# A change to a kernel

A Trainium2 kernel in raw Bass. Each change is traced through the code before it is run; then its result is given, and at the end why.

## The inputs

The reference program's inputs, by name, type and shape:

~~~text
x: float32 [64, 32, 128]
ctx_1024: float32 [64, 257, 128]
mask_Bx1xSxS2_ik1: int32 [64, 1, 32, 257]
L0_xattn_Wq: float32 [128, 128]
L0_xattn_bq: float32 [128]
L0_xattn_Wk: float32 [128, 128]
L0_xattn_bk: float32 [128]
L0_xattn_Wv: float32 [128, 128]
L0_xattn_bv: float32 [128]
L0_xattn_Wo: float32 [128, 128]
L0_xattn_bo: float32 [128]
L0_attn_Wqkv: float32 [128, 384]
L0_attn_bqkv: float32 [384]
L0_attn_W1p: float32 [128, 64]
L0_attn_W2p: float32 [128, 64]
L0_attn_plucker_scale: float32 [16]
L0_attn_Wout: float32 [128, 128]
L0_attn_bout: float32 [128]
L0_ffn_gate_w: float32 [8, 128]
L0_ffn_w13_weight: float32 [8, 512, 128]
L0_ffn_w2_weight: float32 [8, 128, 256]
L1_xattn_W_q: float32 [128, 128]
L1_xattn_b_q: float32 [128]
L1_xattn_W_k: float32 [128, 128]
L1_xattn_b_k: float32 [128]
L1_xattn_W_v: float32 [128, 128]
L1_xattn_b_v: float32 [128]
L1_xattn_W_o: float32 [128, 128]
L1_xattn_b_o: float32 [128]
L1_attn_W1: float32 [128, 384]
L1_attn_b1: float32 [384]
L1_attn_W2: float32 [128, 128]
L1_attn_b2: float32 [128]
L1_ffn_W_router: float32 [128, 8]
L1_ffn_b_router: float32 [8]
L1_ffn_W1: float32 [8, 128, 512]
L1_ffn_b1: float32 [8, 512]
L1_ffn_W2: float32 [8, 512, 128]
L1_ffn_b2: float32 [8, 128]
~~~

## The kernel

This version passes the check below. Parts that the changes do not touch are left out, as marked.

~~~python
from contextlib import ExitStack
import concourse.bass as bass
from concourse import mybir
F32 = mybir.dt.float32
I32 = mybir.dt.int32
ALU = mybir.AluOpType
ACT = mybir.ActivationFunctionType
X = mybir.AxisListType.X
B, S, SK, D = 64, 32, 257, 128
H, DH = 16, 8
GB = 4
NG = B // GB
J = 4
NGR = H // J
U = GB * NGR
KM = 256
E_N = 8
# ... lines 18 to 21 left out
STREAMS = 2
SLOTS = 6
TH = 4
CONST = {}
# ... lines 26 to 32 stand in the diff
BCOL = {n: k for k, n in enumerate(("bq0", "bk0", "bv0", "bq1", "bk1", "bv1",
# ... lines 34 to 70 stand in the diff
def banks_of(kind, l, m):
    return BANKS.get(kind, 1 if kind in FILLS else 0) if kind != "pv" or m == 0 else 0
def group_tasks():
    tasks, needs, last = {}, {}, {}
    def add(kind, l, m, *after, **others):
        before = None
        for e, dur in step_parts(kind, l, m):
            t = (kind, l, m, e)
            tasks[t] = dur
            needs[t] = [before] if before else list(after)
            needs[t] += others.get(("pe", "dve", "act", "pool")[e], [])
            if (kind, l, e) in last:
                needs[t].append(last[kind, l, e])
            last[kind, l, e] = t
            before = t
        return before
# ... lines 87 to 93 left out
    for l in range(2):
# ... lines 95 to 109 left out
        add("sel", l, 0, ("soft", l, U - 1, VACT))
        add("rT", l, 0, ("sel", l, 0, POOL))
        for m in range(2):
# ... lines 113 to 119 stand in the diff
                    add("linesN", 0, 0, ("lines", 0, 0, POOL))
# ... lines 121 to 133 stand in the diff
        if l == 0:
            add("groups", 0, 0, ("route", 0, 0, VACT))
# ... lines 136 to 161 left out
    for t, more in same_turn.items():
        needs[t] += more
    return tasks, needs, again
def list_schedule(n, eng, occ, ndep, dep, dlag, nfol, fol, nbank, frees, frees_k, prio, eager, reach, start, begin, slots):
    left = [0] * n
    at = [0.0] * n
# ... lines 168 to 172 left out
        at[x] = begin
# ... lines 174 to 176 left out
    bank_free = [begin] * 8
    held = 1.0e9
    last = begin
    for _ in range(n):
# ... lines 181 to 217 left out
        t = best_t + occ[x]
        free[pick_e] = t
# ... lines 220 to 226 stand in the diff
            for d in range(ndep[y]):
                if dep[y][d] == x and t + dlag[y][d] > at[y]:
# ... lines 229 to 233 left out
def problem():
    tasks, needs, again = group_tasks()
# ... lines 236 to 252 left out
    for x, mine in enumerate(dep):
        if len(mine) != left[x]:
# ... lines 255 to 269 stand in the diff
    return names, tasks, needs, eng, occ, dep, dlag, fol, nbank, frees, frees_k
def chains(tasks, needs):
    follow = {t: [] for t in tasks}
    for t, before in needs.items():
# ... lines 274 to 284 left out
    names, tasks, needs, eng, occ, dep, dlag, fol, nbank, frees, frees_k = problem()
# ... lines 286 to 288 left out
    start, slots = [0.0] * n, [[0] * NGR for _ in range(n)]
    list_schedule(n, eng, occ, [len(d) for d in dep], dep, dlag, [len(f) for f in fol], fol, nbank, frees, frees_k, prio,
                  EAGER, REACH, start, 25.0, slots)
    orders = {e: [] for e in range(4)}
    for x in sorted(range(n), key=lambda x: start[x]):
        s, (kind, l, m, e), i = names[x]
# ... lines 295 to 297 left out
        s, (kind, l, m, e), i = names[x]
# ... lines 299 to 334 left out
WCOL = {}
_at = 0
for _n, _w in (("q0", 128), ("k0", 128), ("q1", 128), ("k1", 128), ("v01", 256), ("o0", 128), ("o1", 128),
               ("sq0", 128), ("sk0", 128), ("sv0", 128), ("so0", 128), ("sq1", 128), ("sk1", 128), ("sv1", 128),
               ("so1", 128), ("p4", 384), ("gate0", 8), ("gate1", 8)):
# ... lines 340 to 346 stand in the diff
    turns = NG // STREAMS
    bank_fills = [[] for _ in range(8)]
    for step, i in orders[PE]:
# ... lines 350 to 354 left out
    with ExitStack() as ctx:
        def sb(name, shape, dt=F32):
            return ctx.enter_context(nc.sbuf_tensor(name, shape, dt))
        def each(name, shape, dt=F32):
            return [sb(f"{name}{s}", shape, dt) for s in range(STREAMS)]
        def sem(name):
            return ctx.enter_context(nc.semaphore(name))
        def sems(name):
            return [sem(f"{name}{s}") for s in range(STREAMS)]
# ... lines 364 to 377 stand in the diff
            return cst[0:rows, a:b]
        def w(name):
            a, b = WCOL[name]
            return wsq[:, a:b]
        def bc(name, rows=128):
            return bcol[0:rows, BCOL[name]:BCOL[name] + 1]
        ident = c("ident")
# ... lines 385 to 388 left out
        xpb = each("xpb", [128, D])
# ... lines 390 to 401 left out
        xnT = each("xnT", [128, D])
        qs = each("qs", [128, 256])
        BQ = [t[:, :, :, :] for t in each("BQ", [128, GB, J, S])]
        P = each("P", [128, U, SK])
        def over_weights(s, k, rows, *shape):
            names = "a b c"[:2 * len(shape) - 1]
# ... lines 408 to 421 stand in the diff
        PT = each("PT", [128, 2, 1024])
        tT = each("tT", [U, 128])
        On = each("On", [128, J, GB, S])
        lines = each("lines", [128, 576])
        p4 = [t[:, 0:384].rearrange("p (k c) -> p k c", k=4) for t in lines]
        pa = [t[:, 384:480] for t in lines]
# ... lines 428 to 430 left out
        lsq = each("lsq", [128, 96])
# ... lines 432 to 438 stand in the diff
        gs = each("gs", [128, 4])
        cmp8 = each("cmp8", [128, E_N, 2, E_N])
# ... lines 441 to 445 left out
        sums_done = sems("sums_done")
        x_in, ctx_in, mask_in, x_out = sems("x_in"), sems("ctx_in"), sems("mask_in"), sems("x_out")
        mask_bias, mask_min, mask_scale = sems("mask_bias"), sems("mask_min"), sems("mask_scale")
# ... lines 449 to 460 stand in the diff
            sems("p4_done"), sems("lines_step"), sems("lss_done"), sems("lrn_done"), sems("lT_done"), sems("lq_done"), sems("lk_done"))
        soft, ssub_done, sexp_done, sn_done, spt_done = (
            sems("softmax_step"), sems("ssub_done"), sems("sexp_done"), sems("sn_done"), sems("spt_done"))
        route_step, gate_exp, comb_done, comT_done = sems("route_step"), sems("gate_exp"), sems("comb_done"), sems("comT_done")
        th_done, t_done, h_vec, h_act = sems("th_done"), sems("t_done"), sems("h_vec"), sems("h_act")
        bank_full = [sem(f"bank_full{k}") for k in range(8)]
        block = ctx.enter_context(nc.Block())
        def at(i, l, n, k):
            return i * (2 * n) + (l * n + k)
# ... lines 470 to 472 left out
        def wait_full(eng, i, step, k=0):
            eng.wait_ge(bank_full[bank_of[step, i, k]], full_at[step, i, k])
        def read(step, bk=0):
            kind, s, l, m = step
            return {
                "kproj": (kT_done[s], 4, 2 * l + m + 1), "vproj": (v_done[s], 4, m + 1),
                "kvtail": (kvtail_done[s], 3, 3), "lnT": (xnT_done[s], 6, 3 * l + m + 1),
                "qproj": (q_done[s], 2, l + 1),
# ... lines 481 to 491 stand in the diff
                "down": (x_done[s], 21, 10 * l + 3 + m), "wT": (comT_done[s], 1, 1), "wb2": (x_done[s], 21, 21),
            }[kind]
        def wait_empty(eng, i, step, k=0):
            mine, n = bank_fills[bank_of[step, i, k]], fill_at[step, i, k]
            if n:
                held, turn, held_k = mine[n - 1]
                semaphore, each_turn, count = read(held, held_k)
# ... lines 499 to 505 stand in the diff
                wait(sp, semaphore, value)
                sp.sem_inc(sp_took, 1)
            def load_ctx(i, s):
# ... lines 509 to 511 left out
                sp.dma_start(ctxT[s][:, :], ctx_d[i * STREAMS + s]).then_inc(ctx_in[s], 16)
# ... lines 513 to 521 left out
            for i in range(turns):
# ... lines 523 to 526 left out
                if i == 0:
                    for dst, src, loaded in ((w13[:, :, :], w13_d, experts0_in), (w2a[:, :, :, :], w2a_d, experts0_in),
                                             (w1[:, :, :], w1_d, experts1_in), (w2b[:, :, :, :], w2b_d, experts1_in)):
                        sp.dma_start(dst, src).then_inc(loaded, 16)
            for s in range(STREAMS):
                sp.wait_ge(x_out[s], turns * 16)
# ... lines 533 to 540 stand in the diff
            for (kind, s, l, m), i in orders[POOL]:
                if kind == "mask":
                    pool.wait_ge(mask_in[s], i * 64 + 64)
                    taken()
                    nc.gpsimd.tensor_scalar(mbias[s], maskb[s][:, :, :], 0, BIG, ALU.is_equal,
                                            ALU.mult).then_inc(mask_bias[s], 1)
                elif kind == "ln":
                    pool.wait_ge(mean_done[s], at(i, l, 3, m + 1))
                    nc.gpsimd.tensor_tensor(veps[s][:, :], mv[s][:, 1:2], c("eps"), ALU.add).then_inc(eps_done[s], 1)
                    pool.wait_ge(eps_done[s], at(i, l, 3, m + 1))
                    nc.gpsimd.tensor_tensor(rstd[s][:, :], veps[s][:, :], c("mhalf"),
                                            ALU.pow).then_inc(rstd_done[s], 1)
                elif kind == "xpb":
# ... lines 554 to 556 left out
                    else:
                        pool.wait_ge(x_done[s], i * 21 + (10 * l + m))
                    src = xin[s] if (l, m) == (0, 0) else xs[s]
                    nc.gpsimd.tensor_tensor(xpb[s][:, :], src[:, :], bo[:, 2 * l + m, :],
                                            ALU.add).then_inc(xpb_done[s], 1)
                elif kind in ("bq", "qk"):
# ... lines 563 to 569 stand in the diff
                        c("head_n" if (kind, l) == ("bq", 0) else "head_q").unsqueeze(1).unsqueeze(3).broadcast_to((128, GB, J, S)),
                        ALU.mult).then_inc(bx_done[s], 1)
# ... lines 572 to 577 left out
                elif kind == "lines":
# ... lines 579 to 587 left out
                    nc.gpsimd.tensor_tensor(lsq[s][:, :], ln6[s][:, :], ln6[s][:, :],
                                            ALU.mult).then_inc(lines_step[s], 1)
                elif kind == "linesN":
                    pool.wait_ge(lss_done[s], i + 1)
                    nc.gpsimd.tensor_tensor(lnn[s][:, :], lss[s][:, :], c("half").broadcast_to((128, H)),
# ... lines 593 to 599 stand in the diff
                elif kind == "linesT":
# ... lines 601 to 614 stand in the diff
                                            rsum[s][:, :].unsqueeze(2).broadcast_to((128, U, S)),
                                            ALU.mult).then_inc(sn_done[s], 1)
                elif kind == "kvtail":
                    pool.wait_ge(kvtail_done[s], i * 3 + 3)
                    for k in range(2):
                        ins = nc.gpsimd.tensor_tensor(
# ... lines 621 to 625 left out
        def _(pe):
# ... lines 627 to 633 left out
            for step, i in orders[PE]:
# ... lines 635 to 700 left out
                elif kind == "tailV":
# ... lines 702 to 708 left out
                    ins.then_inc(attn_done[s], 1)
                elif kind == "rT":
                    pe.wait_ge(wsel_done[s], at(i, l, 1, 1))
                    for b in range(GB):
                        ins = nc.tensor.transpose(
                            ps[:, 128 * b:128 * b + 128],
# ... lines 715 to 725 stand in the diff
                    nc.tensor.matmul(ps[:, 128:256], w(f"sk{l}"), xnT[s][:, :], start=True,
# ... lines 727 to 738 stand in the diff
                    nc.tensor.matmul(ps[:, 0:384], xnT[s][:, :], w("p4"), start=True,
# ... lines 740 to 763 stand in the diff
                        ins = nc.tensor.transpose(ps[:, 128 * b:128 * b + 128], sP[s][:, 4 * b:4 * b + 4, :],
# ... lines 765 to 780 stand in the diff
                    nc.tensor.matmul(ps[:, 0:E_N], xnT[s][:, :], w(f"gate{l}"), start=True,
                                     stop=True).then_inc(full, 1)
# ... lines 783 to 794 left out
                    semaphore, n, k = read(("up", s, l, m))
# ... lines 796 to 808 left out
        def _(act):
            act.wait_ge(constants_in, 16 * SETUP_LOADS)
            for step, i in orders[VACT]:
# ... lines 812 to 843 left out
                elif kind == "tailT":
                    wait_full(act, i, step)
                    nc.scalar.copy(tT[s][:, :], ps[0:U, 0:128]).then_inc(tail_done[s], 1)
                elif kind == "rT":
                    wait_full(act, i, step)
                    nc.scalar.copy(On[s][:, :, :, :].rearrange("p j b s -> p b j s"),
                                   ps[:, :].rearrange("p (b j s) -> p b j s", b=GB, j=J)).then_inc(rT_done[s], 1)
                elif kind == "qk":
# ... lines 852 to 857 stand in the diff
                elif kind == "lines":
                    wait_full(act, i, step)
# ... lines 860 to 866 stand in the diff
                elif kind == "sptrans":
                    wait_full(act, i, step)
                    nc.scalar.copy(sS[s][:, :, :], ps[:, :]).then_inc(spt_done[s], 1)
                elif kind == "route":
                    act.wait_ge(route_step[s], i * ROUTE_N + (1 if l == 0 else ROUTE_0 + 2))
                    src = ps[:, 0:E_N] if l == 0 else sc[s][:, :]
                    nc.scalar.activation(sc2[s][:, :], src, ACT.Exp,
                                         bias=col[s][:, 0:1]).then_inc(gate_exp[s], 1)
# ... lines 875 to 890 left out
                elif kind == "store":
                    act.wait_ge(x_done[s], i * 21 + 21)
                    act.dma_start(out_d[i * STREAMS + s], xs[s][:, :]).then_inc(x_out[s], 16)
                elif kind == "wT":
                    wait_full(act, i, step)
                    nc.scalar.copy(comT[s][:, :], ps[0:E_N, 0:128]).then_inc(comT_done[s], 1)
        @block.vector
# ... lines 898 to 904 stand in the diff
            def ranks(i, s, start, src, n, const):
                a = src.unsqueeze(1).broadcast_to((128, n, n))
# ... lines 907 to 916 left out
            for step, i in orders[DVE]:
# ... lines 918 to 943 left out
                elif kind == "lnT":
                    src = xin[s] if (l, m) == (0, 0) else xs[s]
                    dve.wait_ge(rstd_done[s], at(i, l, 3, m + 1))
                    if (l, m) == (0, 0):
# ... lines 948 to 959 stand in the diff
                    if l == 0:
# ... lines 961 to 970 left out
                elif kind == "sel":
                    dve.wait_ge(exp_done[s], at(i, l, U, U))
                    nc.vector.reciprocal(rsum[s][:, :], sums[s][:, :]).then_inc(rsum_done[s], 1)
                elif kind == "snorm":
                    dve.wait_ge(sexp_done[s], at(i, l, 1, 1))
                    nc.vector.tensor_reduce(sums[s][:, :], sP[s][:, :, :], X, ALU.add).then_inc(sums_done[s], 1)
                    dve.wait_ge(sums_done[s], at(i, l, 1, 1))
# ... lines 978 to 993 stand in the diff
                    if (l, m) == (0, 0):
                        wait(dve, x_out[s], i * 16)
                    nc.vector.tensor_tensor(xs[s][:, :], ps[:, 0:128], xpb[s][:, :], ALU.add).then_inc(x_done[s], 1)
# ... lines 997 to 1000 left out
                elif kind == "linesU":
                    dve.wait_ge(lines_step[s], i * 6 + 5)
# ... lines 1003 to 1033 stand in the diff
                    base = i * ROUTE_N + l * ROUTE_0
                    if l == 0:
                        nc.vector.tensor_reduce(col[s][:, 0:1], ps[:, 0:E_N], X, ALU.max,
# ... lines 1037 to 1043 stand in the diff
                                                negate=True).then_inc(route_step[s], 1)
                elif kind == "groups":
                    base = i * ROUTE_N
# ... lines 1047 to 1114 left out
def constants():
# ... lines 1116 to 1118 left out
    def put(name, value):
        a, b = CONST[name]
        value = np.asarray(value, np.float32)
        k[0:value.shape[0], a:b] = value.reshape(value.shape[0], -1)
# ... lines 1123 to 1128 left out
    tril = (np.arange(S)[None, :] <= (p % 32)[:, None]).astype(np.float32)
# ... lines 1130 to 1132 left out
    for name, n in (("order8", E_N), ("order4", 4)):
        e, f = np.arange(n)[:, None], np.arange(n)[None, :]
        put(name, np.broadcast_to(np.stack([f < e, f > e], 1).reshape(1, -1), (128, 2 * n * n)))
# ... lines 1136 to 1145 stand in the diff
    return k
def kernel(**inputs):
# ... lines 1148 to 1159 left out
    wsq = np.concatenate(
# ... lines 1161 to 1164 left out
         a["L1_ffn_W_router"]], 1)
    bcol = np.concatenate(
# ... lines 1167 to 1173 stand in the diff
    cx = a["ctx_1024"].reshape(NG, GB, SK, D)
    tail = cx[:, :, KM, :].transpose(0, 2, 1)
# ... lines 1176 to 1193 left out
~~~

## The check

Each version is built for the chip and then run in the instruction-level simulator with its race detector on. The run must end, and the outputs must be finite and agree with the reference within bounds. A version can fail by a data race, a semaphore race, a deadlock, NaN or inf, wrong values, a read of memory that it has not written, or a refusal by the build. The simulator fills memory that was never written with NaN and refuses most reads of bytes that still belong to an earlier tile. The race detector takes semaphore waits and drains, with what follows from them, as order. Queue order serves between TensorE's matmuls and transposes, except in the row-tile case below; on another engine it does not order a compute instruction's write after an earlier compute instruction's read, whatever the distance. It also counts as data races, when nothing orders them, two engines on one PSUM bank and 32-partition quadrant, reads included; two matmuls from different row tiles of one tiling mode into one bank and quadrant; and two Pool instructions in which different Q7 cores both read or both write the same 16 partitions, the cores being counted from each operand's start partition. A wait on an engine's compute instruction covers its earlier compute instructions. Most reads of SBUF or PSUM bytes last written under another tensor's name are refused, padding included.

## Change 1, to the kernel above

~~~diff
--- before.py
+++ after.py
@@ -26,7 +26,7 @@
 _at = 0
 for _n, _w in (("ident", 128), ("head_q", 4), ("head_n", 4), ("quad", 4), ("causal0", 32),
                ("tril", 32), ("causal1", 32), ("order8", 128), ("order4", 32), ("tail_block", 512),
-               ("jmat", 96), ("head_p", 4), ("head_j", 4), ("group_p", 4), ("half", 1), ("mhalf", 1), ("eps", 1)):
+               ("jmat", 128), ("head_j", 4), ("half", 1), ("mhalf", 1), ("eps", 1)):
     CONST[_n] = (_at, _at + _w)
     _at += _w
 NCONST = _at
@@ -34,37 +34,36 @@
                                     "sq0", "sk0", "sv0", "sq1", "sk1", "sv1", "plucker"))}
 NBCOL = len(BCOL) + 4 * E_N
 OUT, OUT_V = ("o0", "so0", "o1", "so1"), ("bv0", "sv0", "bv1", "sv1")
-BROW = {"o0": 0, "so0": 128, "o1": 256, "so1": 384, "router": 512}
 NBROW = 520
 PE, DVE, VACT, POOL = 0, 1, 2, 3
 AFTER = (0.22, 0.15, 0.18, 0.15)
 MM, TR = 0.235, 0.118
 def step_parts(kind, l, m):
     return {
-        "mask": ((POOL, 3.8), (DVE, 1.3)), "kproj": ((PE, 4 * MM), (VACT, .60)),
-        "vproj": ((PE, 4 * MM), (VACT, .50)), "kvtail": ((PE, .80), (DVE, .75), (POOL, 2.1)),
-        "ln": ((DVE, .35), (POOL, .85)), "xpb": ((POOL, .45),),
-        "lnT": ((DVE, .2), (PE, TR), (VACT, .2)),
-        "qproj": ((PE, MM), (VACT, .2)), "bq": ((POOL, 1.05),),
-        "scores": ((PE, .70),), "soft": ((DVE, .50 - .15 * l), (VACT, .50 - .03 * l)),
-        "ptrans": ((PE, 4 * TR), (VACT, .50)), "pv": ((PE, .62),),
+        "mask": ((POOL, 3.8), (DVE, 1.3)), "kproj": ((PE, 4 * MM), (VACT, .58)),
+        "vproj": ((PE, 4 * MM), (VACT, .47)), "kvtail": ((PE, .95), (DVE, .65), (POOL, 2.45)),
+        "ln": ((DVE, .53), (POOL, .78)), "xpb": ((POOL, .45),),
+        "lnT": ((DVE, .26), (PE, TR + .05), (VACT, .17)),
+        "qproj": ((PE, MM), (VACT, .26)), "bq": ((POOL, 1.02),),
+        "scores": ((PE, .66),), "soft": ((DVE, .49 - .155 * l), (VACT, .505 - .04 * l)),
+        "ptrans": ((PE, 4 * TR + .03), (VACT, .47)), "pv": ((PE, .58),),
         "tailT": ((PE, TR), (VACT, .2)), "tailV": ((PE, 4 * MM),),
-        "sel": ((DVE, .1), (POOL, 1.05)), "rT": ((PE, 4 * TR), (VACT, .55)),
-        "norm": ((DVE, .65),), "oproj": ((PE, 4 * MM), (DVE, .22)),
-        "qk": ((PE, 2 * MM), (VACT, .2), (DVE, .65), (POOL, 1.05)), "vself": ((PE, .75), (VACT, .2)),
+        "sel": ((DVE, .17), (POOL, 1.02)), "rT": ((PE, 4 * TR + .05), (VACT, .47)),
+        "norm": ((DVE, .65 + .2 * m), (POOL, 1.1)), "oproj": ((PE, MM + .05), (DVE, .22)),
+        "qk": ((PE, 2 * MM + .1), (VACT, .52), (POOL, 1.03)), "vself": ((PE, .5), (VACT, .2)),
         "lines": ((PE, 3 * MM), (VACT, .4), (POOL, 1.6)),
         "linesN": ((DVE, .17), (POOL, 2.95)), "linesU": ((DVE, .37), (POOL, .31)),
-        "linesT": ((PE, TR), (VACT, .2), (POOL, 1.05)), "jlines": ((PE, MM), (DVE, .62)),
-        "sscore": ((PE, 4 * MM * (2 - l)), (DVE, 1.35 + .7 * l), (POOL, 1.05), (VACT, .52)),
+        "linesT": ((PE, TR), (VACT, .2), (POOL, 1.05)), "jlines": ((PE, MM), (VACT, .17)),
+        "sscore": ((PE, .1 + .42 * (2 - l)), (DVE, 1.55 + .65 * l), (POOL, 1.03), (VACT, .54)),
         "snorm": ((DVE, .75), (POOL, 1.05)),
-        "sptrans": ((PE, 4 * TR), (VACT, .5)), "spv": ((PE, .62),),
-        "route": ((PE, .12), (DVE, .12 + .2 * l), (VACT, .12)), "groups": ((DVE, 1.5),), "pick": ((DVE, 1.9),),
-        "up": (((PE, 4 * MM), (VACT, .3), (DVE, .85)) if l == 0 else
+        "sptrans": ((PE, 4 * TR + .05), (VACT, .47)), "spv": ((PE, .35),),
+        "route": ((PE, .2), (DVE, .1 + .27 * l), (VACT, .15)), "groups": ((DVE, 1.45),), "pick": ((DVE, 1.55),),
+        "up": (((PE, 4 * MM), (VACT, .28), (DVE, .79)) if l == 0 else
                ((PE, 4 * MM), (VACT, 1.06)) if m % 2 else ((PE, 4 * MM), (DVE, 1.06))),
-        "down": ((PE, 2 * MM * (l + 1)), (DVE, .28)), "wT": ((PE, TR), (VACT, .2)),
+        "down": ((PE, 2 * MM * (l + 1) + .02), (DVE, .27)), "wT": ((PE, TR), (VACT, .2)),
         "wb2": ((PE, MM), (DVE, .22)), "store": ((VACT, .1),),
     }[kind]
-BANKS = {"scores": NGR, "pv": 1, "spv": 1}
+BANKS = {"scores": NGR, "sscore": NGR, "pv": 1, "spv": GB}
 FILLS = ("kproj", "vproj", "kvtail", "lnT", "qproj", "scores", "ptrans", "tailT", "rT", "oproj", "qk", "vself",
          "lines", "linesT", "jlines", "sscore", "sptrans", "route", "up", "down", "wT", "wb2")
 ARRIVES = {("mask", 0): 9.0, ("kproj", 0): 6.0, ("ln", 0): 5.0, ("xpb", 0): 5.0, ("oproj", 0): 3.0}
@@ -113,7 +112,6 @@
             add("xpb", l, m, *([("oproj", l, 0, DVE)] if m else [x_from] if l else []))
             if m:
                 add("qk", l, 0, ("lnT", l, 1, VACT))
-                needs["qk", l, 0, POOL] = [("qk", l, 0, VACT)]
                 add("vself", l, 0, ("lnT", l, 1, VACT))
                 if l == 0:
                     add("lines", 0, 0, ("lnT", 0, 1, VACT))
@@ -121,13 +119,13 @@
                     add("linesU", 0, 0, ("linesN", 0, 0, POOL))
                     add("linesT", 0, 0, ("linesU", 0, 0, POOL))
                     add("jlines", 0, 0, ("linesT", 0, 0, VACT))
-                add("sscore", l, 0, ("qk", l, 0, DVE), ("qk", l, 0, POOL),
-                    *([] if l else [("linesT", 0, 0, POOL), ("jlines", 0, 0, DVE)]))
+                add("sscore", l, 0, ("qk", l, 0, POOL),
+                    *([] if l else [("linesT", 0, 0, POOL), ("jlines", 0, 0, VACT)]))
                 add("snorm", l, 0, ("sscore", l, 0, VACT))
                 add("sptrans", l, 0, ("snorm", l, 0, POOL))
                 add("spv", l, 0, ("sptrans", l, 0, VACT), ("vself", l, 0, VACT))
             add("norm", l, m, *([("spv", l, 0, PE)] if m else [("rT", l, 0, VACT), ("tailV", l, 0, PE)]))
-            add("oproj", l, m, ("norm", l, m, DVE), dve=[("xpb", l, m, POOL)])
+            add("oproj", l, m, ("norm", l, m, POOL), dve=[("xpb", l, m, POOL)])
             add("ln", l, m + 1, ("oproj", l, m, DVE))
             add("lnT", l, m + 1, ("ln", l, m + 1, POOL))
         add("route", l, 0, ("lnT", l, 2, VACT))
@@ -220,7 +218,9 @@
         if t > last:
             last = t
         if frees[x] >= 0:
-            bank_free[slots[frees[x]][frees_k[x]]] = t + 0.1
+            for k in range(nbank[frees[x]]):
+                if frees_k[x] < 0 or frees_k[x] == k:
+                    bank_free[slots[frees[x]][k]] = t + 0.1
         ready[pick_e].remove(x)
         for f in range(nfol[x]):
             y = fol[x][f]
@@ -255,15 +255,15 @@
             pairs = {y: max(g for z, g in zip(mine, dlag[x]) if z == y) for y in mine}
             dep[x], dlag[x] = list(pairs), list(pairs.values())
     nbank = [banks_of(*t[:3]) if t[3] == PE else 0 for _, t, _ in names]
-    frees, frees_k = [-1] * len(names), [0] * len(names)
+    frees, frees_k = [-1] * len(names), [-1] * len(names)
     for q, (s, (kind, l, m, e), i) in enumerate(names):
         if kind == "soft":
             if e == (VACT if l else DVE):
                 frees[q], frees_k[q] = number[s, ("scores", l, m // NGR, PE), i], m % NGR
         elif kind == "norm":
             frees[q] = number[s, ("spv" if m else "pv", l, 0, PE), i]
-        elif kind in FILLS and e == {"qk": DVE, "route": VACT, "up": step_parts("up", l, m)[-1][0]}.get(kind, [
-                x for x, _ in step_parts(kind, l, m)[1:] if x in (DVE, VACT)][0] if kind not in BANKS else 9):
+        elif kind in FILLS and e == {"route": VACT, "up": step_parts("up", l, m)[-1][0]}.get(kind, [
+                x for x, _ in step_parts(kind, l, m)[1:] if x in (DVE, VACT)][0] if kind not in ("scores", "pv", "spv") else 9):
             frees[q] = number[s, (kind, l, m, PE), i]
         elif kind == "lnT" and e == VACT:
             frees[q] = number[s, (kind, l, m, PE), i]
@@ -340,7 +340,7 @@
     WCOL[_n] = (_at, _at + _w)
     _at += _w
 WSQ = _at
-SETUP_LOADS = 5
+SETUP_LOADS = 6
 EXPERT_LOADS = 2
 def perceiver(nc, x_d, ctx_d, mask_d, wsq_d, w13_d, w2a_d, w1_d, w2b_d, const_d, bcol_d, brow_d, b2_d, out_d):
     orders, bank_of = build_order()
@@ -364,14 +364,14 @@
         bank = [ctx.enter_context(nc.psum_tensor(f"bank{k}", [128, 512], F32)) for k in range(8)]
         cst = sb("cst", [128, NCONST])
         bcol = sb("bcol", [128, NBCOL])
-        brow = sb("brow", [128, NBROW])
+        router = sb("router", [128, E_N])
         wsq = sb("wsq", [128, WSQ])
         w13 = sb("w13", [128, E_N, 512])
         w2a = sb("w2a", [128, E_N, 2, 128])
         w1 = sb("w1", [128, E_N, 512])
         w2b = sb("w2b", [128, E_N, 4, 128])
         b2 = sb("b2", [E_N, 128])
-        jscaled = sb("jscaled", [96, 96])
+        jscaled = sb("jscaled", [128, 128])
         bo = sb("bo", [128, 4, D])
         def c(name, rows=128):
             a, b = CONST[name]
@@ -408,14 +408,14 @@
             sizes = dict(zip(names.split(), shape))
             return (P[s][0:rows, :, :].rearrange("p u k -> p (u k)")[:, 512 * k:512 * k + 512]
                     .rearrange(f"p ({names}) -> p {names}", **sizes))
-        KB = [over_weights(s, 1, 128, NGR, 128) for s in range(STREAMS)]
         VS = [over_weights(s, 2, 128, GB, NGR, 32)[:, :, 0, :] for s in range(STREAMS)]
         sS = [over_weights(s, 3, 128, U, S) for s in range(STREAMS)]
         sP = [over_weights(s, 4, 128, U, S) for s in range(STREAMS)]
-        LQ = [over_weights(s, 5, 96, GB, J, S) for s in range(STREAMS)]
-        LK = [over_weights(s, 6, 96, GB, NGR, S) for s in range(STREAMS)]
+        LQ = [over_weights(s, 5, 128, GB, J, S) for s in range(STREAMS)]
+        LK = [over_weights(s, 6, 128, GB, 128)[:, 0, :] for s in range(STREAMS)]
         th = [[over_weights(s, 4 + e // 2, 128, 2, 256)[:, e % 2, :] for e in range(TH)] for s in range(STREAMS)]
         HT = [[over_weights(s, (0, 1, 2, 3, 6, 7)[e], 128, 1, 512)[:, 0, :] for e in range(SLOTS)] for s in range(STREAMS)]
+        rows_in = P[0][:, 0:2, 0:256]
         nmax = each("nmax", [128, U])
         sums = each("sums", [128, U])
         rsum = each("rsum", [128, U])
@@ -432,7 +432,8 @@
         lss = each("lss", [128, H])
         lnn = each("lnn", [128, H])
         lrn = each("lrn", [128, H])
-        lT = each("lT", [96, 128])
+        lT = each("lT", [128, 128])
+        lp = each("lp", [128, H, 8])
         sc = each("sc", [128, E_N])
         sc2 = each("sc2", [128, E_N])
         col = each("col", [128, 4])
@@ -449,12 +450,13 @@
         kT_done, v_done, kvtail_done, vtail_done = sems("kT_done"), sems("v_done"), sems("kvtail_done"), sems("vtail_done")
         stats_done, mean_done, eps_done, rstd_done = sems("stats_done"), sems("mean_done"), sems("eps_done"), sems("rstd_done")
         xn_done, xnT_done = sems("xn_done"), sems("xnT_done")
-        q_done, qk_done, kb_done, vs_done = sems("q_done"), sems("qk_done"), sems("kb_done"), sems("vs_done")
+        q_done, qk_done, vs_done = sems("q_done"), sems("qk_done"), sems("vs_done")
         bx_done = sems("bx_done")
         max_done, exp_done = sems("max_done"), sems("exp_done")
         pt_done, pv_done, tail_done = sems("pt_done"), sems("pv_done"), sems("tail_done")
         attn_done, rsum_done, wsel_done, rT_done, on_done = (
             sems("attn_done"), sems("rsum_done"), sems("wsel_done"), sems("rT_done"), sems("on_done"))
+        osum_step = sems("osum_step")
         bo_full, bo_done = sem("bo_full"), sem("bo_done")
         x_done, xpb_done = sems("x_done"), sems("xpb_done")
         p4_done, lines_step, lss_done, lrn_done, lT_done, lq_done, lk_done = (
@@ -481,11 +483,11 @@
                 "scores": ((max_done[s], 2 * U, NGR * m + bk + 1) if l == 0 else
                            (exp_done[s], 2 * U, U + NGR * m + bk + 1)),
                 "ptrans": (pt_done[s], U, l * U // 2 + m + 1),
-                "pv": (on_done[s], 4, 2 * l + 1), "spv": (on_done[s], 4, 2 * l + 2),
+                "pv": (on_done[s], 10, 5 * l + 1), "spv": (on_done[s], 10, 5 * l + 2 + bk),
                 "tailT": (tail_done[s], 2, l + 1), "rT": (rT_done[s], 2, l + 1),
-                "oproj": (x_done[s], 21, 10 * l + m + 1), "qk": (kb_done[s], 2, l + 1),
+                "oproj": (x_done[s], 21, 10 * l + m + 1), "qk": (qk_done[s], 4, 2 * l + 2),
                 "vself": (vs_done[s], 2, l + 1), "lines": (p4_done[s], 1, 1), "linesT": (lT_done[s], 1, 1),
-                "jlines": (lk_done[s], 1, 1), "sscore": (soft[s], 5, 1 + 2 * l),
+                "jlines": (lk_done[s], 1, 1), "sscore": (soft[s], 11, 5 * l + bk + 1),
                 "sptrans": (spt_done[s], 2, l + 1), "route": (gate_exp[s], 2, l + 1),
                 "up": ((h_vec[s], 12, m + 1) if l == 0 else (h_act[s], 4, m // 2 + 1) if m % 2 else
                        (h_vec[s], 12, 8 + m // 2 + 1)),
@@ -499,7 +501,8 @@
                 eng.wait_ge(semaphore, turn * each_turn + count)
         @block.sync
         def _(sp):
-            for dst, src in ((cst[:, :], const_d), (bcol[:, :], bcol_d), (brow[:, :], brow_d), (wsq[:, :], wsq_d),
+            for dst, src in ((cst[:, :], const_d), (bcol[:, :], bcol_d), (rows_in, brow_d[:, 0:512]),
+                             (router[:, :], brow_d[:, 512:520]), (wsq[:, :], wsq_d),
                              (b2[:, :], b2_d)):
                 sp.dma_start(dst, src).then_inc(constants_in, 16)
             def wait_own(semaphore, value):
@@ -533,8 +536,10 @@
         @block.gpsimd
         def _(pool):
             pool.wait_ge(constants_in, 16 * SETUP_LOADS)
-            nc.gpsimd.tensor_scalar(jscaled[:, :], c("jmat", 96), bc("plucker", 96), None,
+            nc.gpsimd.tensor_scalar(jscaled[:, :], c("jmat"), bc("plucker"), None,
                                     ALU.mult).then_inc(jscaled_done, 1)
+            for s in range(STREAMS):
+                nc.gpsimd.memset(lp[s][:, :, :], 0.0)
             pool.wait_ge(bo_done, 1)
             def taken():
                 pool.sem_inc(pool_took, 1)
@@ -563,7 +568,7 @@
                     if kind == "bq":
                         pool.wait_ge(q_done[s], at(i, l, 1, 1))
                     else:
-                        pool.wait_ge(qk_done[s], at(i, l, 1, 1))
+                        pool.wait_ge(qk_done[s], at(i, l, 2, 1))
                     nc.gpsimd.tensor_tensor(
                         BQ[s],
                         qs[s][:, 0:128].rearrange("p (b s) -> p b s", b=GB).unsqueeze(2).broadcast_to((128, GB, J, S)),
@@ -593,7 +598,7 @@
                                             ALU.pow).then_inc(lines_step[s], 1)
                 elif kind == "linesU":
                     pool.wait_ge(lrn_done[s], i * 2 + 2)
-                    nc.gpsimd.tensor_tensor(pa[s][:, :].rearrange("p (h c) -> p h c", c=6),
+                    nc.gpsimd.tensor_tensor(lp[s][:, :, 0:6],
                                             ln6[s][:, :].rearrange("p (h c) -> p h c", c=6),
                                             lrn[s][:, :].unsqueeze(2).broadcast_to((128, H, 6)),
                                             ALU.mult).then_inc(lines_step[s], 1)
@@ -601,14 +606,22 @@
                     pool.wait_ge(lT_done[s], i + 1)
                     nc.gpsimd.tensor_tensor(
                         LQ[s][:, :, :, :],
-                        lT[s][:, :].rearrange("p (b s) -> p b s", b=GB).unsqueeze(2).broadcast_to((96, GB, J, S)),
-                        c("head_p", 96).unsqueeze(1).unsqueeze(3).broadcast_to((96, GB, J, S)),
+                        lT[s][:, :].rearrange("p (b s) -> p b s", b=GB).unsqueeze(2).broadcast_to((128, GB, J, S)),
+                        c("head_j").unsqueeze(1).unsqueeze(3).broadcast_to((128, GB, J, S)),
                         ALU.mult).then_inc(lq_done[s], 1)
                 elif kind == "sscore":
-                    pool.wait_ge(soft[s], i * 5 + 2 + 3 * l)
+                    pool.wait_ge(soft[s], i * 11 + 5 + 6 * l)
                     nc.gpsimd.tensor_tensor(sS[s][:, :, :], sS[s][:, :, :],
                                             nmax[s][:, :].unsqueeze(2).broadcast_to((128, U, S)),
                                             ALU.subtract).then_inc(ssub_done[s], 1)
+                elif kind == "norm":
+                    pool.wait_ge(on_done[s], i * 10 + 5 * l + 1 + 4 * m)
+                    n = i * 8 + 4 * l + 2 * m
+                    nc.gpsimd.tensor_tensor(On[s][:, 0:2, :, :], On[s][:, 0:2, :, :], On[s][:, 2:4, :, :],
+                                            ALU.add).then_inc(osum_step[s], 1)
+                    pool.wait_ge(osum_step[s], n + 1)
+                    nc.gpsimd.tensor_tensor(On[s][:, 0, :, :], On[s][:, 0, :, :], On[s][:, 1, :, :],
+                                            ALU.add).then_inc(osum_step[s], 1)
                 elif kind == "snorm":
                     pool.wait_ge(rsum_done[s], at(i, l, 2, 2))
                     nc.gpsimd.tensor_tensor(sP[s][:, :, :], sP[s][:, :, :],
@@ -715,11 +728,9 @@
                             wsel[s][:, NGR * b:NGR * b + NGR, :, :], ident)
                     ins.then_inc(full, 1)
                 elif kind == "oproj":
-                    pe.wait_ge(on_done[s], at(i, l, 2, m + 1))
-                    for j in range(J):
-                        ins = nc.tensor.matmul(ps[:, 0:128], On[s][:, j, :, :], w(OUT[2 * l + m]),
-                                               start=(j == 0), stop=(j == J - 1))
-                    ins.then_inc(full, 1)
+                    pe.wait_ge(osum_step[s], i * 8 + 4 * l + 2 * m + 2)
+                    nc.tensor.matmul(ps[:, 0:128], On[s][:, 0, :, :], w(OUT[2 * l + m]), start=True,
+                                     stop=True).then_inc(full, 1)
                 elif kind == "qk":
                     pe.wait_ge(xnT_done[s], at(i, l, 3, 2))
                     nc.tensor.matmul(ps[:, 0:128], w(f"sq{l}"), xnT[s][:, :], start=True, stop=True)
@@ -727,12 +738,12 @@
                                      stop=True).then_inc(full, 1)
                 elif kind == "vself":
                     pe.wait_ge(xnT_done[s], at(i, l, 3, 2))
-                    a = WCOL[f"sv{l}"][0]
                     for b in range(GB):
-                        for g in range(NGR):
-                            ins = nc.tensor.matmul(ps[32 * g:32 * g + 32, 32 * b:32 * b + 32],
-                                                   xnT[s][:, 32 * b:32 * b + 32], wsq[:, a + 32 * g:a + 32 * g + 32],
-                                                   start=True, stop=True, tile_position=(0, 32 * g))
+                        for p in range(NGR):
+                            a = WCOL[f"sv{l}"][0] + 32 * ((p - b) % NGR)
+                            ins = nc.tensor.matmul(ps[32 * p:32 * p + 32, 32 * b:32 * b + 32],
+                                                   xnT[s][:, 32 * b:32 * b + 32], wsq[:, a:a + 32],
+                                                   start=True, stop=True, tile_position=(0, 32 * p))
                     ins.then_inc(full, 1)
                 elif kind == "lines":
                     pe.wait_ge(xnT_done[s], at(i, l, 3, 2))
@@ -740,24 +751,30 @@
                                      stop=True).then_inc(full, 1)
                 elif kind == "linesT":
                     pe.wait_ge(lines_step[s], i * 6 + 6)
-                    nc.tensor.transpose(ps[0:96, 0:128], pa[s][:, :], ident).then_inc(full, 1)
+                    nc.tensor.transpose(ps[:, 0:128], lp[s][:, :, :], ident).then_inc(full, 1)
                 elif kind == "jlines":
                     pe.wait_ge(lT_done[s], i + 1)
-                    nc.tensor.matmul(ps[0:96, 0:128], jscaled[:, :], lT[s][:, :], start=True,
+                    nc.tensor.matmul(ps[:, 0:128], jscaled[:, :], lT[s][:, :], start=True,
                                      stop=True).then_inc(full, 1)
                 elif kind == "sscore":
                     pe.wait_ge(bx_done[s], at(i, l, 2, 2))
-                    pe.wait_ge(kb_done[s], at(i, l, 1, 1))
+                    pe.wait_ge(qk_done[s], at(i, l, 2, 2))
                     if l == 0:
                         pe.wait_ge(lq_done[s], i + 1)
                         pe.wait_ge(lk_done[s], i + 1)
+                    for g in range(NGR):
+                        wait_empty(pe, i, step, g)
+                    factors = ([(BQ[s], qs[s][:, 128:256])] if l else
+                               [(BQ[s], qs[s][:, 128:256]), (LQ[s][:, :, :, :], LK[s])])
                     for b in range(GB):
-                        o = ps[:, 128 * b:128 * b + 128]
-                        ins = nc.tensor.matmul(o, BQ[s][:, b, :, :], KB[s][:, :, 32 * b:32 * b + 32], start=True, stop=(l == 1))
-                        if l == 0:
-                            ins = nc.tensor.matmul(o, LQ[s][:, b, :, :], LK[s][:, b, :, :], start=False,
-                                                   stop=True)
-                    ins.then_inc(full, 1)
+                        for n, (queries, keys) in enumerate(factors):
+                            for g in range(NGR):
+                                rows, p = slice(32 * g, 32 * g + 32), (g + b) % NGR
+                                ins = nc.tensor.matmul(bank[bank_of[step, i, p]][:, 32 * b:32 * b + 32], queries[rows, b, :, :],
+                                                       keys[rows, 32 * b:32 * b + 32], start=(n == 0),
+                                                       stop=(n == len(factors) - 1), tile_position=(32 * g, 0))
+                                if b == GB - 1 and n == len(factors) - 1:
+                                    ins.then_inc(bank_full[bank_of[step, i, p]], 1)
                 elif kind == "sptrans":
                     pe.wait_ge(sn_done[s], at(i, l, 1, 1))
                     for b in range(GB):
@@ -765,16 +782,16 @@
                                                   ident)
                     ins.then_inc(full, 1)
                 elif kind == "spv":
-                    ps = bank[bank_of[step, i, 0]]
-                    wait_empty(pe, i, step)
+                    for b in range(GB):
+                        wait_empty(pe, i, step, b)
                     pe.wait_ge(spt_done[s], at(i, l, 1, 1))
                     pe.wait_ge(vs_done[s], at(i, l, 1, 1))
                     for b in range(GB):
-                        for g in range(NGR):
-                            rows = slice(32 * g, 32 * g + 32)
-                            ins = nc.tensor.matmul(ps[rows, 128 * b:128 * b + 128], VS[s][rows, b, :],
+                        for p in range(NGR):
+                            rows, g = slice(32 * p, 32 * p + 32), (p - b) % NGR
+                            ins = nc.tensor.matmul(bank[bank_of[step, i, b]][32 * g:32 * g + 32, 0:128], VS[s][rows, b, :],
                                                    sS[s][rows, 4 * b:4 * b + 4, :], start=True, stop=True,
-                                                   tile_position=(32 * g, 32 * g))
+                                                   tile_position=(32 * p, 32 * g))
                     ins.then_inc(attn_done[s], 1)
                 elif kind == "route":
                     pe.wait_ge(xnT_done[s], at(i, l, 3, 3))
@@ -852,6 +869,11 @@
                     wait_full(act, i, step)
                     nc.scalar.activation(qs[s][:, 0:128], ps[:, 0:128], ACT.Identity,
                                          bias=bc(f"sq{l}")).then_inc(qk_done[s], 1)
+                    nc.scalar.activation(qs[s][:, 128:256], ps[:, 128:256], ACT.Identity,
+                                         bias=bc(f"sk{l}")).then_inc(qk_done[s], 1)
+                elif kind == "jlines":
+                    wait_full(act, i, step)
+                    nc.scalar.copy(LK[s], ps[:, 0:128]).then_inc(lk_done[s], 1)
                 elif kind == "vself":
                     wait_full(act, i, step)
                     nc.scalar.copy(VS[s], ps[:, 0:128].rearrange("p (b f) -> p b f", b=GB)).then_inc(vs_done[s], 1)
@@ -860,7 +882,7 @@
                     nc.scalar.copy(p4[s], ps[:, 0:384]).then_inc(p4_done[s], 1)
                 elif kind == "linesT":
                     wait_full(act, i, step)
-                    nc.scalar.copy(lT[s][:, :], ps[0:96, 0:128]).then_inc(lT_done[s], 1)
+                    nc.scalar.copy(lT[s][:, :], ps[:, 0:128]).then_inc(lT_done[s], 1)
                 elif kind == "sscore":
                     act.wait_ge(ssub_done[s], at(i, l, 1, 1))
                     nc.scalar.activation(sP[s][:, :, :], sS[s][:, :, :], ACT.Exp).then_inc(sexp_done[s], 1)
@@ -898,7 +920,7 @@
         def _(dve):
             dve.wait_ge(constants_in, 16 * SETUP_LOADS)
             dve.wait_ge(bo_full, 1)
-            nc.vector.tensor_tensor(bo[:, :, :].rearrange("p n d -> p (n d)"), bank[0][:, :], brow[:, 0:512],
+            nc.vector.tensor_tensor(bo[:, :, :].rearrange("p (u n) d -> p u (n d)", u=2), bank[0][:, :].rearrange("p (u c) -> p u c", u=2), rows_in,
                                     ALU.add).then_inc(bo_done, 1)
             def taken():
                 dve.sem_inc(dve_took, 1)
@@ -948,12 +970,6 @@
                         wait(dve, xnT_done[s], i * 6)
                     nc.vector.tensor_scalar(xn[s][:, :], src[:, :], mv[s][:, 0:1], rstd[s][:, 0:1], ALU.subtract,
                                             ALU.mult).then_inc(xn_done[s], 1)
-                elif kind == "qk":
-                    wait_full(dve, i, step)
-                    dve.wait_ge(qk_done[s], at(i, l, 1, 1))
-                    nc.vector.scalar_tensor_tensor(
-                        KB[s], ps[:, 128:256].unsqueeze(1).broadcast_to((128, NGR, 128)), bc(f"sk{l}"),
-                        c("quad").unsqueeze(2).broadcast_to((128, NGR, 128)), ALU.add, ALU.mult).then_inc(kb_done[s], 1)
                 elif kind == "soft":
                     ps = bank[bank_of[("scores", s, l, m // NGR), i, m % NGR]]
                     wait_full(dve, i, ("scores", s, l, m // NGR), m % NGR)
@@ -978,16 +994,18 @@
                     nc.vector.reciprocal(rsum[s][:, :], sums[s][:, :]).then_inc(rsum_done[s], 1)
                 elif kind == "norm":
                     dve.wait_ge(attn_done[s], at(i, l, 2, m + 1))
-                    weighted = On[s][:, :, :, :].rearrange("p j b s -> p b j s")
                     if m == 0:
                         dve.wait_ge(rT_done[s], at(i, l, 1, 1))
+                        weighted = On[s][:, :, :, :].rearrange("p j b s -> p b j s")
                         ps = bank[bank_of[("pv", s, l, 0), i, 0]]
-                        weights = weighted
+                        nc.vector.tensor_tensor(weighted, ps[:, :].rearrange("p (b j s) -> p b j s", b=GB, j=J), weighted,
+                                                ALU.mult).then_inc(on_done[s], 1)
                     else:
-                        ps = bank[bank_of[("spv", s, l, 0), i, 0]]
-                        weights = c("head_j").unsqueeze(1).unsqueeze(3).broadcast_to((128, GB, J, S))
-                    nc.vector.tensor_tensor(weighted, ps[:, :].rearrange("p (b j s) -> p b j s", b=GB, j=J), weights,
-                                            ALU.mult).then_inc(on_done[s], 1)
+                        for b in range(GB):
+                            ps = bank[bank_of[("spv", s, l, 0), i, b]]
+                            nc.vector.tensor_tensor(On[s][:, :, b, :], ps[:, 0:128].rearrange("p (j s) -> p j s", j=J),
+                                                    c("head_j").unsqueeze(2).broadcast_to((128, J, S)),
+                                                    ALU.mult).then_inc(on_done[s], 1)
                 elif kind == "oproj":
                     wait_full(dve, i, step)
                     dve.wait_ge(xpb_done[s], at(i, l, 2, m + 1))
@@ -1003,31 +1021,21 @@
                     nc.vector.tensor_scalar(lnn[s][:, :], lnn[s][:, :], 1e-12, None, ALU.max).then_inc(lrn_done[s], 1)
                     dve.wait_ge(lrn_done[s], i * 2 + 1)
                     nc.vector.reciprocal(lrn[s][:, :], lnn[s][:, :]).then_inc(lrn_done[s], 1)
-                elif kind == "jlines":
-                    wait_full(dve, i, step)
-                    nc.vector.tensor_tensor(
-                        LK[s][:, :, :, :],
-                        ps[0:96, 0:128].rearrange("p (b s) -> p b s", b=GB).unsqueeze(2)
-                        .broadcast_to((96, GB, NGR, S)),
-                        c("group_p", 96).unsqueeze(1).unsqueeze(3).broadcast_to((96, GB, NGR, S)),
-                        ALU.mult).then_inc(lk_done[s], 1)
                 elif kind == "sscore":
-                    wait_full(dve, i, step)
-                    p3 = ps[:, :].rearrange("p (u k) -> p u k", k=S)
-                    base = i * 5 + 2 * l
-                    if l == 0:
-                        nc.vector.tensor_tensor(sS[s][:, :, :], p3,
-                                                c("causal0").unsqueeze(1).broadcast_to((128, U, S)),
-                                                ALU.add).then_inc(soft[s], 1)
-                    else:
-                        nc.vector.tensor_tensor(sS[s][:, :, :], p3,
-                                                c("tril").unsqueeze(1).broadcast_to((128, U, S)),
-                                                ALU.mult).then_inc(soft[s], 1)
-                        dve.wait_ge(soft[s], base + 1)
+                    base = i * 11 + 5 * l
+                    by_place = sS[s][:, :, :].rearrange("p (b g) k -> p b g k", g=NGR)
+                    for g in range(NGR):
+                        wait_full(dve, i, step, g)
+                        nc.vector.tensor_tensor(by_place[:, :, g, :],
+                                                bank[bank_of[step, i, g]][:, 0:128].rearrange("p (b k) -> p b k", b=GB),
+                                                c("tril" if l else "causal0").unsqueeze(1).broadcast_to((128, GB, S)),
+                                                ALU.mult if l else ALU.add).then_inc(soft[s], 1)
+                    if l:
+                        dve.wait_ge(soft[s], base + 4)
                         nc.vector.tensor_tensor(sS[s][:, :, :], sS[s][:, :, :],
                                                 c("causal1").unsqueeze(1).broadcast_to((128, U, S)),
                                                 ALU.add).then_inc(soft[s], 1)
-                    dve.wait_ge(soft[s], base + 1 + l)
+                    dve.wait_ge(soft[s], base + 4 + l)
                     nc.vector.tensor_reduce(nmax[s][:, :], sS[s][:, :, :], X, ALU.max).then_inc(soft[s], 1)
                 elif kind == "route":
                     wait_full(dve, i, step)
@@ -1037,7 +1045,7 @@
                                                 negate=True).then_inc(route_step[s], 1)
                     else:
                         nc.vector.tensor_tensor(sc[s][:, :], ps[:, 0:E_N],
-                                                brow[:, BROW["router"]:BROW["router"] + E_N],
+                                                router[:, :],
                                                 ALU.add).then_inc(route_step[s], 1)
                         dve.wait_ge(route_step[s], base + 1)
                         nc.vector.tensor_reduce(col[s][:, 0:1], sc[s][:, :], X, ALU.max,
@@ -1136,10 +1144,7 @@
     put("tail_block", np.arange(U)[:, None] == np.arange(512)[None, :] // 32)
     j6 = np.array([[0, 0, 0, 0, 0, 1], [0, 0, 0, 0, -1, 0], [0, 0, 0, 1, 0, 0], [0, 0, 1, 0, 0, 0],
                    [0, -1, 0, 0, 0, 0], [1, 0, 0, 0, 0, 0]], np.float32)
-    put("jmat", np.kron(np.eye(H), j6.T))
-    q = np.arange(96)
-    put("head_p", (q % 24)[:, None] // 6 == np.arange(J))
-    put("group_p", q[:, None] // 24 == np.arange(NGR))
+    put("jmat", np.kron(np.eye(H), np.pad(j6.T, ((0, 2), (0, 2)))))
     put("half", np.full((128, 1), 0.5))
     put("mhalf", np.full((128, 1), -0.5))
     put("eps", np.full((128, 1), EPS))
@@ -1167,7 +1172,7 @@
         [np.stack([a["L0_xattn_bq"], a["L0_xattn_bk"], a["L0_xattn_bv"], a["L1_xattn_b_q"], a["L1_xattn_b_k"],
                    a["L1_xattn_b_v"], bqkv[0:128], bqkv[128:256], bqkv[256:384],
                    b1a[part[0]], b1a[part[1]], b1a[part[2]],
-                   np.resize(np.repeat(a["L0_attn_plucker_scale"], 6), 128)], 1),
+                   np.repeat(a["L0_attn_plucker_scale"], 8)], 1),
          a["L1_ffn_b1"].reshape(4 * E_N, 128).T], 1)
     brow = np.broadcast_to(np.concatenate([a["L0_xattn_bo"], a["L0_attn_bout"], a["L1_xattn_b_o"], a["L1_attn_b2"],
                                            a["L1_ffn_b_router"]])[None, :], (128, NBROW))
~~~

### Trace

1. Hunks in order.
- CONST: `jmat` 96→128; `head_p`, `group_p` go. `BROW` goes.
- `step_parts`: durations; `norm` gains a POOL part, `qk` and `jlines` lose DVE. `BANKS`: `sscore` 4, `spv` 4.
- `group_tasks`: edges of qk, sscore, oproj.
- `list_schedule`/`problem`: `frees_k` -1 frees all banks of a step.
- `SETUP_LOADS` 6; `router` tile; `rows_in` over `P[0]`; `jscaled` 128x128.
- Views: `KB` gone, `LQ` on 128 rows, `LK` [128,128]; `lp`, `lT` 128.
- Semaphores: `kb_done` gone, `osum_step` new; `read` counts for pv, spv, qk, sscore.
- SP loads; Pool jscaled, memset `lp`, qk, linesU, linesT, sscore, norm.
- PE oproj, vself, linesT, jlines, sscore, spv.
- ACT qk, jlines, linesT. DVE bo, qk removed, norm, jlines removed, sscore, route.
- Host constants: `jmat`, plucker.

2. Setup loads. The tuple holds cst, bcol, rows_in, router, wsq, b2: six, so `16 * SETUP_LOADS` = 96 is met only when all have landed. `rows_in` is [128,2,256] against `brow_d[:, 0:512]`; the element counts are equal (512 a partition), and whether the builder insists on equal shapes in a DMA is not shown. The engine ops already pair `sS[s][:, :, :]` with `ps[:, :]`.

3. Is `P[0]` overwritten before DVE reads `rows_in`? The `bo` add is DVE's first op. Pool waits `bo_done`. DVE's layer-0 maximum waits for a scores bank that PE fills after its wait on `bo_done`, and that wait covers the earlier op. The bytes are written and read under one name, P0. `bo` as "p (u n) d -> p u (n d)" is [128,2,256], matching the bank view. Ordered.

4. Semaphore counts. `soft`: l=0 has 4 adds + 1 max = 5, l=1 has 4 multiplies + 1 add + 1 max = 6; total 11. Pool waits `i * 11 + 5 + 6 * l`: 5 and 11. DVE waits base+4, then base+4+l: right. `read` gives 5l+bk+1: 1..4 and 6..9. `on_done`: 1+4 per layer, 10 a turn; Pool waits 1, 5, 6, 10; `read` spv gives 5l+2+bk = 2..5 and 7..10. `osum_step`: 2 per norm, 8 a turn; the second add waits n+1 and PE waits n+2. `qk_done`: 4 a turn; Pool waits 2l+1, PE waits 2l+2. All agree.

5. `On` reuse. DVE's m=1 writes wait `attn_done` of spv. spv depends through xs, ln, lnT on the oproj of m=0, whose PE read precedes spv on the PE queue; the wait covers it. Pool's reads fed that oproj. Closed by `dve.wait_ge(attn_done[s], at(i, l, 2, m + 1))`.

6. Is padding of `lp` unwritten? `nc.gpsimd.memset(lp[s][:, :, :], 0.0)` covers [16,8]; linesU writes 0:6 of each head after waiting on `lrn_done`, which follows later Pool work. PE waits `lines_step` 6, covering the memset. `jmat` is kron(16, 8x8) = 128 and plucker repeats by 8 = 128. Rows 8h+c line up with the per-row-group 32g slice of four heads. `LK` rows 32g give each group its own heads, so `group_p` is not needed.

7. Rotation, as values. sscore puts group g of batch b at place p=(g+b)%4. vself puts group (p-b)%4 at rows 32p; spv reads rows 32p and writes quadrant g=(p-b)%4. b=1, g=0: place 1; vself p=1 uses weights of group 0; spv p=1 writes quadrant 0. Consistent.

8. spv banks. Bank b, quadrant g, is written only by row tile p=(g+b)%4. b=0: tiles 0,1,2,3 into quadrants 0,1,2,3 of its bank; b=1: tile 0 into quadrant 3, tile 1 into quadrant 0, of another bank. Each bank × quadrant sees one row tile. No conflict here.

9. sscore banks. The output is `bank[bank_of[step, i, p]][:, 32 * b:32 * b + 32]`, all 128 partitions, so all four quadrants, with `tile_position=(32 * g, 0)` and K=32 rows. Do different row tiles share a bank? Layer 1, b=0: g=0→bank 0, g=1→1, g=2→2, g=3→3. b=1: g=0→1, g=1→2, g=2→3, g=3→0. Bank of place 1 is written by row tile 1 (b=0, columns 0:32), then by row tile 0 (b=1, columns 32:64), two matmuls on. b=3: g=0→3, g=1→0, g=2→1, g=3→2. By the end every bank has had four row tiles in all its quadrants.

10. Does anything order them? The `wait_empty` calls stand before the b loop and nothing waits within it; the only increments are at b=3. The Trainium skill's PSUM page says different row tiles may not access one bank at the same time, that software must synchronise them, and that such writes raise the collision error. Disjoint columns do not help, as the conflict goes by bank × quadrant. The check's PE queue order excludes row tiles. Layer 0 adds the second factor, so b=0 ends with g=3 n=1 on bank 3, then b=1 g=0 goes to bank 1, last written by tile 1 two matmuls before: the same conflict.

11. Could `start=True` at b=1 spoil sums? In layer 0 both factors of a b precede the next b in issue order, so each column block is complete by then. Values are not the fault.

12. Remaining: `frees_k` -1 releases all four banks of sscore after its DVE part and of spv after norm; lines of the bank search are left out, so whether the schedule always places them is not shown. `qs[:, 128:256]` is written by ACT after `wait_full` on qk, which covers earlier PE reads. The DVE adds take one PSUM input each. Router bytes come from their own DMA.

13. Weighing: the sscore race is certain on any schedule, since it lies within one step's instruction list. The DMA shape question and the unseen bank search are only possible. The forecast is a race report on a PSUM bank in sscore, between matmuls of different row tiles.

Verdict before the run: it fails with a data race (chance of passing: 5 in 100).

### Result

The version failed with a data race.

~~~text
PsumBankConflict: PSUM bank conflict (core 0): PE WRITE(bank6) and the earlier PE WRITE(bank6) both use PSUM bank 6, partitions 0-31, and nothing orders them: the earlier instruction is PE instruction #249 and engine PE is only synchronized with PE instructions through #243. PSUM collision: two Tensor Engine matmuls from different row tiles (stationary operands at SBUF partitions 32 and 0, tiling mode 32x128) write the same PSUM bank quadrant (partitions 0-127 and 0-127) without ordering. The PE array runs different row tiles of one tiling mode concurrently; on trn2 this is NRT error 1004 (PSUM_COLLISION) at 4 or more fp32 columns per matmul and silently wrong sums at 1-2 columns.
Prior Instruction I-2166 :  PE Matmult out=[dt.float32@bank6_set:[[512, 128], [1, 32]]] in=[dt.float32@P0_set+134656:[[4112, 32], [1, 32]], dt.float32@P0_set+134144:[[4112, 32], [1, 128]]] start_tensor_calc=False stop_tensor_calc=True tile_size=(32, 128) tile_position=(32, 0) 
Current Instruction I-2169 :  PE Matmult out=[dt.float32@bank6_set+32:[[512, 128], [1, 32]]] in=[dt.float32@qs0_set+160:[[256, 32], [1, 32]], dt.float32@BQ0_set+128:[[512, 32], [1, 128]]] start_tensor_calc=True stop_tensor_calc=False tile_size=(32, 128) tile_position=(0, 0) 
~~~

## Trying a fix

Step 9 found it: on bank6, place 1, I-2166 is b=0, g=1 at row tile 32 and I-2169 is b=1, g=0 at row tile 0. Here each bank of `sscore`, written in all its quadrants with no wait in the loop, is to keep one row tile, so place becomes g; `vself` and `spv` must drop the same rotation.

~~~diff
--- before.py
+++ after.py
@@ -741,5 +741,5 @@
                     for b in range(GB):
                         for p in range(NGR):
-                            a = WCOL[f"sv{l}"][0] + 32 * ((p - b) % NGR)
+                            a = WCOL[f"sv{l}"][0] + 32 * p
                             ins = nc.tensor.matmul(ps[32 * p:32 * p + 32, 32 * b:32 * b + 32],
                                                    xnT[s][:, 32 * b:32 * b + 32], wsq[:, a:a + 32],
@@ -770,5 +770,5 @@
                         for n, (queries, keys) in enumerate(factors):
                             for g in range(NGR):
-                                rows, p = slice(32 * g, 32 * g + 32), (g + b) % NGR
+                                rows, p = slice(32 * g, 32 * g + 32), g
                                 ins = nc.tensor.matmul(bank[bank_of[step, i, p]][:, 32 * b:32 * b + 32], queries[rows, b, :, :],
                                                        keys[rows, 32 * b:32 * b + 32], start=(n == 0),
@@ -789,5 +789,5 @@
                     for b in range(GB):
                         for p in range(NGR):
-                            rows, g = slice(32 * p, 32 * p + 32), (p - b) % NGR
+                            rows, g = slice(32 * p, 32 * p + 32), p
                             ins = nc.tensor.matmul(bank[bank_of[step, i, b]][32 * g:32 * g + 32, 0:128], VS[s][rows, b, :],
                                                    sS[s][rows, 4 * b:4 * b + 4, :], start=True, stop=True,
~~~

Bank g of `sscore` is written by row tile g alone, so queue order serves. `VS` rows 32p hold group p for every b, matching the transposed weights, and `spv` writes quadrant p from row tile p in each bank. All semaphore counts and bank counts stay. The masks and sums go by place and need no change. The remaining risk is a fault elsewhere in this large change that the early stop hid, such as one in left-out bank handling. Chance of passing: 86 in 100.

The patched version deadlocked.

~~~text
DeadlockException: Deadlock detected!
simulate(): machine quiescent with 29 timeline(s) still parked — deadlock:
  core 0 I-13437: parked on SemWait { wait: SyncWait { sync_type: semaphore, id: 222, ant_name: Some("bank_full3"), wait_mode: sem_ge_imm, wait_value: Some(47), wait_reg: None }, receive_overhead_ns: 8 }
  core 0 I-13439: parked on DeviceAcquire { device: Engine { engine: Activation, component: WAIT_STAGE }, role: OTHER, parts: DeviceParts { mask: 65535, mode: 0 } }
  core 0 I-13441: parked on DeviceAcquire { device: Engine { engine: Activation, component: WAIT_STAGE }, role: OTHER, parts: DeviceParts { mask: 65535, mode: 0 } }
  core 0 I-159: parked on SemWait { wait: SyncWait { sync_type: semaphore, id: 127, ant_name: Some("kvtail_done0"), wait_mode: sem_ge_imm, wait_value: Some(9), wait_reg: None }, receive_overhead_ns: 0 }
[cut]
~~~

### A second try, on top of the first

The collision is gone and its patch stays; a fault that it hid now shows. The cut message parks ACT on `bank_full3` at 47 and another wait on `kvtail_done0` at 9, which is turn i=2, so the counts held for two turns and the engine orders are suspect. The change gave `norm` a POOL part, but `elif kind == "norm":` in `problem` does not test `e`. Both parts free the `pv` or `spv` banks. The DVE part frees them rightly; a new fill may take one, and the POOL part then marks it free again. Likely a third fill enters PE's order too early. `wait_empty` still waits for the second fill's reader, which can stand behind later PE work. Only the DVE part, which `on_done` counts, may free.

~~~diff
--- before.py
+++ after.py
@@ -261,5 +261,5 @@
             if e == (VACT if l else DVE):
                 frees[q], frees_k[q] = number[s, ("scores", l, m // NGR, PE), i], m % NGR
-        elif kind == "norm":
+        elif kind == "norm" and e == DVE:
             frees[q] = number[s, ("spv" if m else "pv", l, 0, PE), i]
         elif kind in FILLS and e == {"route": VACT, "up": step_parts("up", l, m)[-1][0]}.get(kind, [
~~~

Each bank is then freed once per fill, at the same event that `read` names, so PE's order no longer takes a bank whose reader is still to come. The POOL part of `norm` falls to the later branches, and `norm` is neither in `FILLS` nor `lnT`, so it frees nothing. Counts and space do not move. The schedule changes, which may expose a cross-turn hazard not reached before; the other printed freeing parts match `read`, so this weighs little. Chance of passing: 86 in 100.

The patched version passed the check.

The completed run confirms both repairs together. Binding place to row tile cures the collision, and freeing banks on `norm`'s DVE part cures the deadlock; neither adds a wait. The premature third fill rests on left-out scheduler lines and was not observed. The second try's "at the same event that `read` names" is not exact for `sscore` and `spv`: `read` names one DVE instruction for each bank, while the schedule frees all four banks at the end of the DVE part. That is never too early. The rotation is given up, while the 32-row matmuls and the four banks of `sscore` and `spv` stay. The `vself` and `spv` edits were not tested alone, and the patched version was not run on a chip.

## Why change 1 failed

Two rules decide the case. Different row tiles of one tiling mode may not write one PSUM bank and 32-partition quadrant unordered: the Trainium skill's PSUM page states this, and the message repeats it. Before change 1, `sscore` used untiled matmuls over 128 or 96 rows, so no two row tiles met.

The second fault lay in the generated order. The schedule must not mark a bank free before the event that `read` names for the bank's latest fill, because `wait_empty` waits for that event before the next fill. A second release that belongs to an older fill can break this. Before the change `norm` had a DVE part alone, so its untested `elif` freed the bank once, at the right part.

A chip would be harmed by the first fault: by the page and the message, 32 fp32 columns per matmul raise error 1004. The second fault is a wait that is never met.

The trace in hindsight. Steps 9 and 10 decided the first failure: they put row tiles 1 and 0 into the bank of place 1, with no wait in the loop. Their distance is off by one: step 9 has "two matmuls on" and step 10 "last written by tile 1 two matmuls before". The two are three apart, with two matmuls between them. The conflict stands.

Step 2's doubt over the DMA shape is settled for this build, which was built and run to the end.

Step 12 says that the `spv` banks are released "after norm" without asking which part of `norm` does it. Step 1 had noted that `norm` gains a POOL part. The branch shown in the diff's context has no test of `e`, so the second release could have been found from printed lines; the left-out bank search was not needed for that. The patched version keeps the four-bank `spv` and the `frees_k` change, and its pass covers both.

To carry over. When a change splits matmuls into row tiles and picks the output bank by an index that rotates with an outer loop, tabulate bank against row tile over that loop. In one tiling mode each bank and quadrant must see one row tile, or a wait or an explicit drain must stand between two. When a step gains a part on another engine, check every branch that goes by the step's kind alone: no part may free a bank before the reader that the kernel waits for, or after a later fill may have taken the bank.
